# A change to a kernel

A Trainium2 kernel in raw Bass. Each change is traced through the code before it is run; then its result is given, and at the end why.

## The inputs

From the reference program:

~~~python
kernel_name = 'mk_hybrid_d4_jaxref_r8_c36e2b'
~~~

The reference program's inputs, by name, type and shape:

~~~text
L0_attn_a_hidden_states: float32 [2, 1024, 128]
L0_attn_a_Wq: float32 [128, 128]
L0_attn_a_Wk: float32 [128, 128]
L0_attn_a_Wv: float32 [128, 128]
L0_attn_a_Wb: float32 [4, 128]
L0_attn_a_conv_q_w: float32 [128, 4]
L0_attn_a_conv_k_w: float32 [128, 4]
L0_attn_a_conv_v_w: float32 [128, 4]
L0_attn_a_fir_short_filt: float32 [4, 32, 5]
L0_attn_a_fir_long_filt: float32 [4, 32, 64]
L0_attn_a_gate_W1: float32 [128, 144]
L0_attn_a_gate_b1: float32 [128]
L0_attn_a_gate_W2: float32 [4, 128]
L0_attn_a_gate_b2: float32 [4]
L0_attn_a_gate_copy_bias: float32 [4]
L0_attn_a_gate_log_temp: float32 [4]
L0_attn_a_o_norm_w: float32 [32]
L0_attn_a_Wo: float32 [128, 128]
L0_attn_b_W_in: float32 [512, 128]
L0_attn_b_conv_w: float32 [256, 4]
L0_attn_b_conv_b: float32 [256]
L0_attn_b_W_x: float32 [40, 256]
L0_attn_b_W_dt: float32 [256, 8]
L0_attn_b_b_dt: float32 [256]
L0_attn_b_A_log: float32 [256, 16]
L0_attn_b_D: float32 [256]
L0_attn_b_W_out: float32 [128, 256]
L0_ffn_ln_g: float32 [128]
L0_ffn_ln_b: float32 [128]
L0_ffn_abel_w: float32 [128, 128]
L0_ffn_abel_b: float32 [128]
L0_ffn_gate_w_moe: float32 [128, 8]
L0_ffn_gate_b_moe: float32 [8]
L0_ffn_w1: float32 [8, 128, 512]
L0_ffn_b1: float32 [8, 512]
L0_ffn_w2: float32 [8, 512, 128]
L0_ffn_b2: float32 [8, 128]
L0_ffn_gens: float32 [3, 128, 128]
L0_ffn_mix_w: float32 [256, 1]
L0_ffn_mix_b: float32 [1]
L1_attn_a_Wq: float32 [128, 128]
L1_attn_a_Wk: float32 [128, 128]
L1_attn_a_Wv: float32 [128, 128]
L1_attn_a_Wo: float32 [128, 128]
L1_attn_b_w_qk: float32 [128, 128]
L1_attn_b_w_v: float32 [128, 128]
L1_attn_b_w_out: float32 [128, 128]
L1_attn_b_b_out: float32 [128]
L1_attn_b_rotations: float32 [16, 8, 4]
L1_ffn_w1_w: float32 [512, 128]
L1_ffn_w1_s: float32 [512]
L1_ffn_w2_w: float32 [512, 128]
L1_ffn_w2_s: float32 [512]
L1_ffn_h1_w: float32 [512, 512]
L1_ffn_h1_s: float32 [512]
L1_ffn_h2_w: float32 [512, 512]
L1_ffn_h2_s: float32 [512]
L1_ffn_w3_w: float32 [128, 512]
L1_ffn_w3_s: float32 [128]
L2_attn_a_mu0: float32 [128]
L2_attn_a_W_x0: float32 [160, 128]
L2_attn_a_W_x2: float32 [128, 160]
L2_attn_a_x_bias: float32 [5, 128]
L2_attn_a_W_r: float32 [64, 128]
L2_attn_a_W_w1: float32 [64, 128]
L2_attn_a_W_w2: float32 [64, 64]
L2_attn_a_b_w2: float32 [64]
L2_attn_a_W_k: float32 [64, 128]
L2_attn_a_W_v: float32 [128, 128]
L2_attn_a_W_g: float32 [128, 128]
L2_attn_a_bonus: float32 [4, 16]
L2_attn_a_gn_weight: float32 [128]
L2_attn_a_gn_bias: float32 [128]
L2_attn_a_W_o: float32 [128, 128]
L2_attn_b_WQ: float32 [128, 128]
L2_attn_b_WK: float32 [128, 128]
L2_attn_b_WV: float32 [128, 128]
L2_ffn_router_w: float32 [128, 16]
L2_ffn_wg_r: float32 [16, 128, 32]
L2_ffn_wu_r: float32 [16, 128, 32]
L2_ffn_wd_r: float32 [16, 32, 128]
L2_ffn_wg_s: float32 [2, 128, 64]
L2_ffn_wu_s: float32 [2, 128, 64]
L2_ffn_wd_s: float32 [2, 64, 128]
L3_attn_a_queries_weight: float32 [128, 128]
L3_attn_b_Wq: float32 [128, 128]
L3_attn_b_bq: float32 [128]
L3_attn_b_Wk: float32 [128, 128]
L3_attn_b_bk: float32 [128]
L3_attn_b_Wv: float32 [128, 128]
L3_attn_b_bv: float32 [128]
L3_attn_b_Wo: float32 [128, 128]
L3_attn_b_bo: float32 [128]
L3_ffn_Wg: float32 [128, 8]
L3_ffn_W1: float32 [8, 128, 512]
L3_ffn_b1: float32 [8, 512]
L3_ffn_W2: float32 [8, 512, 128]
L3_ffn_b2: float32 [8, 128]
~~~

## The kernel

This version passes the check below. Parts that the changes do not touch are left out, as marked.

~~~python
from contextlib import ExitStack, contextmanager
import numpy as np
import concourse.bass as bass
from concourse import mybir
F32 = mybir.dt.float32
BF16 = mybir.dt.bfloat16
U32 = mybir.dt.uint32
ALU = mybir.AluOpType
ACT = mybir.ActivationFunctionType
AX = mybir.AxisListType
P = 128
D = 128
BATCH = 2
SEQ = 1024
NTOK = BATCH * SEQ
BLK = 512
# ... lines 17 to 49 left out
def blk(i, n=BLK):
    return slice(i * n, (i + 1) * n)
class Core:
    def __init__(self, nc):
        self.nc, self.W, self.buffers = nc, {}, 0
    def sbuf(self, scope, name, shape, dt=F32):
        self.buffers += 1
        return scope.enter_context(self.nc.sbuf_tensor(f"{name}_{self.buffers}", shape, dt))
def turned_spread(nc, out, cols, ident):
    return nc.tensor.matmul(out, cols, ident, start=True, stop=True)
def layernorm(k, src, dst, gain=None, shift=None, beside=None):
    nc, PS = k.nc, k.PS
    sq, rstd = k.lnA, k.rstd
    TB = BLK // P
    with stage(nc, "mean_ready", "centered", "squared", "var_ready", "std_ready", "rstd_ready", "spread_ready", "scaled", "pool_own") as (block, mean_ready, centered, squared, var_ready, std_ready, rstd_ready, spread_ready, scaled, pool_own):
# ... lines 65 to 69 left out
        def _(pe):
# ... lines 71 to 80 left out
            for b in range(NBLK):
                nc.tensor.matmul(PS[:, b, :], k.mean_mat[:, :], src[:, blk(b)], start=True, stop=True).then_inc(mean_ready, 1)
# ... lines 83 to 106 left out
        def _(dve):
            def center(b):
                dve.wait_ge(mean_ready, b + 1)
                nc.vector.tensor_tensor(dst[:, blk(b)], src[:, blk(b)], PS[:, b, :], ALU.subtract).then_inc(centered, 1)
# ... lines 111 to 226 left out
def experts(k, w1, b1, w2, b2, gT, func, acc, H, gb, tmp, tb):
    nc, PS = k.nc, k.PS
    E, C = 8, 4
    with stage(nc, "gate_spread", "gate_copied", "hid_ready", "hid_done", "out_ready", "out_used", "own_d") as (block, gate_spread, gate_copied, hid_ready, hid_done, out_ready, out_used, own_d):
# ... lines 231 to 253 left out
        def _(act):
            for e in range(E):
# ... lines 256 to 258 left out
                nc.scalar.activation(gb[:, e % 2, :], PS[:, 6 + e % 2, :], ACT.Identity).then_inc(gate_copied, 1)
# ... lines 260 to 279 left out
def l3_ffn(k):
    nc, PS, W = k.nc, k.PS, k.W
    E, C, ST = 8, 4, CAP // P
    with ExitStack() as st:
# ... lines 284 to 301 left out
        with stage(nc, "turned", "small_turned", "high_done", "rest_done", "mid_done", "low_done", "own_d") as (block, turned, small_turned, high_done, rest_done, mid_done, low_done, own_d):
# ... lines 303 to 314 left out
            def _(act):
                for b in range(NBLK):
                    act.wait_ge(turned, b + 1)
                    nc.scalar.activation(part(0, b), PS[:, b, :], ACT.Identity).then_inc(high_done, 1)
                for b in range(NBLK):
                    act.wait_ge(rest_done, b + 1)
                    nc.scalar.activation(part(1, b), rest[:, blk(b)], ACT.Identity).then_inc(mid_done, 1)
# ... lines 322 to 340 left out
        with stage(nc, "gather_made", "place_spread", "scatter_made", "x_ready", "x_copied", "gates_ready", "gates_done", "hid_ready", "hid_done",
# ... lines 342 to 406 left out
            def _(act):
                for e in range(E):
# ... lines 409 to 411 left out
                    nc.scalar.activation(XG[:, :], PS[:, 4, 0:CAP], ACT.Identity).then_inc(x_copied, 1)
# ... lines 413 to 418 left out
            def _(dve):
# ... lines 420 to 425 left out
                for e in range(E):
# ... lines 427 to 447 left out
                    nc.vector.tensor_tensor(Y[:, :, :], y, W["L3_ffn_b2"][:, e, :].unsqueeze(1).to_broadcast([P, ST, D]), ALU.add).then_inc(y_taken, 1)
# ... lines 449 to 460 left out
def expm_product(k):
    nc, PS, g = k.nc, k.PS, k.W["L0_ffn_gens"]
# ... lines 463 to 466 left out
    with ExitStack() as st:
# ... lines 468 to 475 left out
        with stage(nc, "g2_ready", "g2_copied", "g4_ready", "g4_copied", "g3_ready", "summed", "horner", "square_ready", "square_copied", "last_ready", "last_copied", "turn_ready", "turn_copied", "own_d") as (block, g2_ready, g2_copied, g4_ready, g4_copied, g3_ready, summed, horner, square_ready, square_copied, last_ready, last_copied, turn_ready, turn_copied, own_d):
# ... lines 477 to 512 left out
            def _(act):
                for s in range(2):
                    act.wait_ge(g2_ready, s + 1)
                    nc.scalar.activation(G2[:, s, :, :], triple(s), ACT.Identity).then_inc(g2_copied, 1)
                for s in range(2):
                    act.wait_ge(g4_ready, s + 1)
                    nc.scalar.activation(G4[:, s, :, :], triple(2 + s), ACT.Identity).then_inc(g4_copied, 1)
                for i in range(SQ - 1):
                    act.wait_ge(square_ready, 2 * i + 2)
                    nc.scalar.activation(T[(i + 1) % 2][:, 1, :, :], triple(2 + 2 * i + 1), ACT.Identity).then_inc(square_copied, 1)
            @block.vector
            def _(dve):
# ... lines 525 to 551 left out
                for h in range(2):
                    nc.vector.tensor_copy(k.mixm[:, h, :], k.W["L0_ffn_mix_w"][:, h:h + 1].to_broadcast([P, P])).then_inc(own_d, 1)
# ... lines 554 to 558 left out
    nc, PS, W = k.nc, k.PS, k.W
# ... lines 560 to 599 left out
    nc, PS, W = k.nc, k.PS, k.W
# ... lines 601 to 651 left out
    nc, PS, W = k.nc, k.PS, k.W
# ... lines 653 to 698 left out
HG = 4
NT = SEQ // P
# ... lines 701 to 705 left out
def head_attention(k, pre, causal):
    nc, PS, W = k.nc, k.PS, k.W
# ... lines 708 to 718 left out
    G1, G2, NX, UNITS = len(first), len(second), 12, 4 * BATCH
# ... lines 720 to 727 left out
    with ExitStack() as st:
# ... lines 729 to 740 left out
        STORED = [st.enter_context(nc.semaphore(f"at_stored{n}")) for n in range(4)]
        LOADED = [st.enter_context(nc.semaphore(f"at_loaded{n}")) for n in range(3)]
        LOWS = [st.enter_context(nc.semaphore(f"at_lows{n}")) for n in range(2)]
        LOWERED = [st.enter_context(nc.semaphore(f"at_lowered{n}")) for n in range(2)]
        with ExitStack() as early:
# ... lines 746 to 770 left out
            with stage(nc, "proj", "v_proj", "high_done", "rest_done", "mid_done", "low_done", "v_out", "own_d", "own_p", "rows_made") as (
# ... lines 772 to 786 left out
                def _(act):
                    def mid(m):
                        act.wait_ge(rest_done, m + 1)
                        nc.scalar.activation(CUT3[:, m % 4, 1, :], REST[:, m % 2, :], ACT.Identity).then_inc(mid_done, 1)
                    for m in range(2 * NBLK):
# ... lines 792 to 794 left out
                        nc.scalar.activation(CUT3[:, m % 4, 0, :], PS[:, m % 6, :], ACT.Identity, bias=0.0 if causal else W[pre + ("bk" if m % 2 else "bq")]).then_inc(high_done, 1)
# ... lines 796 to 799 left out
                def _(dve):
# ... lines 801 to 812 left out
                    def take_values(b):
                        dve.wait_ge(v_proj, b + 1)
                        src = PS[:, 6 + b % 2, :].rearrange("p (t h d) -> p t h d", t=HALF, h=16)
                        out = V1[:, HALF * b:HALF * b + HALF, :, 1:9]
                        if causal:
                            nc.vector.tensor_copy(out, src).then_inc(v_out, 1)
                        else:
                            bv = W[pre + "bv"].rearrange("p (h d) -> p h d", h=16).unsqueeze(1).to_broadcast([P, HALF, 16, 8])
                            nc.vector.tensor_tensor(out, src, bv, ALU.add).then_inc(v_out, 1)
# ... lines 822 to 864 left out
        with stage(nc, "rows_ready", "s_ready", "s_maxed", "padded", "m_turned", "own_d", "m_split", "st_ready", "exp_done", "pv_done",
# ... lines 866 to 868 left out
            MISC = 7
            @block.tensor
            def _(pe):
                used = {"m": 0, "n": 0, "g": 0, "y": 0}
                def free_misc(kind):
                    if used["m"]:
                        pe.wait_ge(m_split, used["m"])
                    if used["n"]:
                        pe.wait_ge(normed, used["n"])
                    if used["g"]:
                        pe.wait_ge(oc_done, used["g"])
                    if used["y"]:
                        pe.wait_ge(y_added, used["y"])
                    used[kind] += 1
                def score(u, x, g):
                    n = N1 * u + HG * x + g
                    i, c, e = first[x]
                    if x == 0 and g == 0:
                        pe.wait_ge(LOADED[u % 3], 16 * 12 * (u // 3 + 1))
                        if causal:
                            pe.wait_ge(rows_ready, u + 1)
# ... lines 890 to 918 left out
                def turn_maxima(u, h):
                    pe.wait_ge(padded, 2 * u + h + 1)
                    free_misc("m")
                    nc.tensor.transpose(PS[0:16, MISC, 0:P], NM[:, h, :, :].rearrange("p g i -> p (g i)"), k.ident[:, :]).then_inc(m_turned, 1)
# ... lines 923 to 934 left out
                def project(b, h):
                    free_misc("y")
                    nc.tensor.matmul(PS[:, MISC, :], W[pre + "Wo"], OC[:, h, :], start=True, stop=True).then_inc(y_ready, 1)
# ... lines 938 to 962 left out
            def _(act):
                def take_output(u, h):
# ... lines 965 to 967 left out
                    nc.scalar.activation(OT[:, h, :], PS[:, 6, :], ACT.Identity).then_inc(ot_done, 1)
                def take_gathered(b, h):
# ... lines 970 to 972 left out
                    nc.scalar.activation(OC[:, h, :], PS[:, MISC, :], ACT.Identity).then_inc(oc_done, 1)
# ... lines 974 to 991 left out
            if causal:
                @block.gpsimd
                def _(pool):
                    for u in range(UNITS):
# ... lines 996 to 998 left out
                        pool.tensor_copy(QX[96:102, u % 3, :, :], SLT[96:102, HG * r:HG * r + HG].unsqueeze(2).to_broadcast([6, HG, SEQ])).then_inc(rows_ready, 1)
            @block.sync
            def _(sp):
                def load(u):
                    heads, tokens = slice(HG * (u % 4), HG * (u % 4) + HG), blk(u // 4, SEQ)
# ... lines 1004 to 1008 left out
                    for n in range(3):
                        rows = slice(24 * n, 24 * n + 24)
                        sp.dma_start(QX[rows, u % 3, :, :], parts[0, heads, :, :, tokens].rearrange("g c d t -> (c d) g t")).then_inc(LOADED[u % 3], 16)
                        for c in range(3):
                            rows = slice(24 * n + 8 * c, 24 * n + 8 * c + 8)
                            sp.dma_start(KX[rows, u % 3, :, :], parts[1, heads, n, :, tokens].rearrange("g d t -> d g t")).then_inc(LOADED[u % 3], 16)
# ... lines 1015 to 1029 left out
            def _(dve):
# ... lines 1031 to 1056 left out
                def normalise(u, h):
# ... lines 1058 to 1063 left out
                    nc.vector.tensor_tensor(out, o[:, :, :, 1:9], RQ[:, h, :, :].unsqueeze(3).to_broadcast([P, HALF, HG, 8]), ALU.mult).then_inc(normed, 1)
                def add(b, h):
                    dve.wait_ge(y_ready, 2 * b + h + 1)
                    xb = k.X[:, SEQ * b + BLK * h:SEQ * b + BLK * h + BLK]
                    if causal:
                        nc.vector.tensor_tensor(xb, xb, PS[:, MISC, :], ALU.add).then_inc(y_added, 1)
                    else:
                        nc.vector.scalar_tensor_tensor(out=xb, in0=PS[:, MISC, :], scalar=W[pre + "bo"], in1=xb, op0=ALU.add, op1=ALU.add).then_inc(y_added, 1)
# ... lines 1072 to 1096 left out
def l2b(k):
    nc, PS, W = k.nc, k.PS, k.W
    with ExitStack() as st:
# ... lines 1100 to 1114 left out
        with nc.Fori(0, NTOK - SEQ + 1, SEQ) as tok:
            with stage(nc, "x_copied", "proj", "own_d", "own_a") as (block, x_copied, proj, own_d, own_a):
                @block.scalar
                def _(act):
                    nc.scalar.activation(XB[:, :], k.XN[:, bass.ds(tok, SEQ)], ACT.Identity).then_inc(x_copied, 1)
                    for n in range(2):
                        act.wait_ge(proj, 3 + n)
                        nc.scalar.activation(V[:, blk(n, 4), :], PS[:, 4 + n, :].rearrange("p (a b) -> p a b", b=P), ACT.Identity).then_inc(own_a, 1)
# ... lines 1123 to 1225 left out
def l3a(k):
    nc, PS, W = k.nc, k.PS, k.W
    with ExitStack() as st:
# ... lines 1229 to 1250 left out
        with stage(nc, "km_done", "proj", "q_done", "xm_done", "scored", "masked", "summed", "s_done", "out_ready", "added") as (block, km_done, proj, q_done, xm_done, scored, masked, summed, s_done, out_ready, added):
            @block.tensor
            def _(pe):
# ... lines 1254 to 1258 left out
                def scores(c):
# ... lines 1260 to 1263 left out
                    for s in range(4):
                        for g in range(4):
                            rows = slice(32 * g, 32 * g + 32)
# ... lines 1267 to 1275 left out
                def values(c):
                    pe.wait_ge(masked, 2 * c + 2)
                    pe.wait_ge(xm_done, c + 1)
                    for s in range(4):
                        for g in range(4):
                            rows = slice(32 * g, 32 * g + 32)
# ... lines 1282 to 1296 left out
            def _(act):
                def keys(b):
                    if b >= 2:
                        act.wait_ge(scored, 4 * (b - 1))
                    for s in range(4):
                        a = nc.scalar.activation(KM[:, b % 2, s, :], k.XN[:, blk(b)], ACT.Identity, scale=RMASK[:, s:s + 1])
                    a.then_inc(km_done, 1)
                keys(0)
                for c in range(NTILE):
                    act.wait_ge(proj, c + 1)
                    nc.scalar.activation(QC[:, c % 4, :], PS[:, 4 + c % 2, 0:P], ACT.Identity)
                    if c >= 4:
                        act.wait_ge(xm_done, c - 3)
                    nc.scalar.activation(XT[:, c % 4, :], PS[:, 4 + c % 2, P:2 * P], ACT.Identity).then_inc(q_done, 1)
# ... lines 1311 to 1313 left out
            def _(pool):
                for c in range(NTILE):
# ... lines 1316 to 1318 left out
                    pool.tensor_tensor(XM[:, c % 4, :, :], XT[:, c % 4, :].unsqueeze(1).to_broadcast([P, 4, P]), CMASK[:, :, :], ALU.mult).then_inc(xm_done, 1)
            @block.vector
            def _(dve):
                def mask(c):
# ... lines 1323 to 1325 left out
                    for g in (0, 2):
                        sc = PS[:, g:g + 2, :].rearrange("p g (s q) -> p g s q", q=P)
                        nc.vector.tensor_tensor(PT[:, c % 2, g:g + 2, :, :], sc, TRI[:, :].unsqueeze(1).unsqueeze(1).to_broadcast([P, 2, 4, P]), ALU.mult).then_inc(masked, 1)
# ... lines 1329 to 1350 left out
def l0b(k):
    nc, PS, W = k.nc, k.PS, k.W
    NS, R = 16, 8
    with ExitStack() as st:
# ... lines 1355 to 1380 left out
        with nc.Fori(0, NTOK - SEQ + 1, SEQ) as tok:
            with stage(nc, "u_ready", "z_ready", "u_done", "z_done", "conv_done", "uc_done", "own_d") as (block, u_ready, z_ready, u_done, z_done, conv_done, uc_done, own_d):
# ... lines 1383 to 1391 left out
                def _(act):
                    for n in range(4):
                        act.wait_ge(u_ready, n + 1)
                        nc.scalar.activation(U[:, n // 2, 3 + (n % 2) * BLK:3 + (n % 2 + 1) * BLK], PS[:, n, :], ACT.Identity).then_inc(u_done, 1)
# ... lines 1396 to 1463 left out
            with stage(nc, "b_ready", "c_ready", "b_copied", "a_done", "bu_done", "scanned", "hc_done", "y_added", "y_done") as (block, b_ready, c_ready, b_copied, a_done, bu_done, scanned, hc_done, y_added, y_done):
# ... lines 1465 to 1489 left out
                def _(act):
                    for n in range(NS):
# ... lines 1492 to 1494 left out
                        nc.scalar.activation(BS[:, n % 2, :], PS[:, 4:6, :].rearrange("p a b -> p (a b)"), ACT.Identity).then_inc(b_copied, 1)
# ... lines 1496 to 1549 left out
def l2a(k):
    nc, PS, W = k.nc, k.PS, k.W
    DK = 16
    pre = "L2_attn_a_"
    with ExitStack() as st:
# ... lines 1555 to 1580 left out
        with nc.Fori(0, NTOK - SEQ + 1, SEQ) as tok:
            with stage(nc, "x_done", "xx_done", "xp_ready", "xp_done", "mu_ready", "mu_used", "own_d") as (block, x_done, xx_done, xp_ready, xp_done, mu_ready, mu_used, own_d):
                @block.scalar
                def _(act):
                    nc.scalar.activation(XS[:, 1:], k.XN[:, bass.ds(tok, SEQ)], ACT.Identity).then_inc(x_done, 1)
# ... lines 1586 to 1602 left out
                def _(pe):
# ... lines 1604 to 1609 left out
                    for i in range(5):
                        if i >= 2:
                            pe.wait_ge(mu_used, i - 1)
                        q = slice(32 * i, 32 * i + 32) if i < 4 else slice(0, 32)
# ... lines 1614 to 1659 left out
            with stage(nc, "high_done", "rest_done", "mid_done", "low_done") as (block, high_done, rest_done, mid_done, low_done):
                @block.scalar
                def _(act):
                    for n in range(3):
                        nc.scalar.activation(HM[:, n, :], RKD[:, n, :], ACT.Identity).then_inc(high_done, 1)
                    for n in range(3):
                        act.wait_ge(rest_done, n + 1)
                        nc.scalar.activation(HM[64:P, n, :], RKD[64:P, n, :], ACT.Identity).then_inc(mid_done, 1)
# ... lines 1668 to 1750 left out
def l0a(k):
    nc, PS, W = k.nc, k.PS, k.W
# ... lines 1753 to 1757 left out
    with ExitStack() as st:
# ... lines 1759 to 1795 left out
        with stage(nc, "exp_done", "own_d") as (block, exp_done, own_d):
# ... lines 1797 to 1800 left out
            def _(dve):
                own = Link(dve, own_d)
                dve.wait_ge(exp_done, 1)
                nc.vector.tensor_copy(WBX[:, :, :], W[pre + "Wb"].unsqueeze(2).to_broadcast([P, 4, 32]))
                nc.vector.tensor_copy(W2X[:, :, :], W[pre + "W2"].unsqueeze(2).to_broadcast([P, 4, 32]))
# ... lines 1806 to 1818 left out
        with batches() as tok:
            with stage(nc, "p_ready", "in_done", "conv_done", "act_done", "beta_ready", "own_d") as (block, p_ready, in_done, conv_done, act_done, beta_ready, own_d):
# ... lines 1821 to 1830 left out
                def _(act):
                    for n in range(3):
                        act.wait_ge(p_ready, n + 1)
                        nc.scalar.activation(QI[n][:, PADC:], wide(2 * n), ACT.Identity).then_inc(in_done, 1)
# ... lines 1835 to 1851 left out
            with stage(nc, "squared", "sum_ready", "root_done", "own_d") as (block, squared, sum_ready, root_done, own_d):
                @block.scalar
                def _(act):
                    for n, src in enumerate((Q, KK)):
                        nc.scalar.activation((FS, FL)[n][:, :], src[:, :], ACT.Square).then_inc(squared, 1)
# ... lines 1857 to 1880 left out
            with ExitStack() as st2:
# ... lines 1882 to 1896 left out
                def chunk_pass(at, turn, matrices, state):
# ... lines 1898 to 1900 left out
                    with stage(nc, "spread_done", "prod", "taken", "ws_ready", "u_done", "o_ready", "ks_ready", "s_done", "o_taken", "window_done", "scaled", "added", "fir_done", "dve_taps") as (block, spread_done, prod, taken, ws_ready, u_done, o_ready, ks_ready, s_done, o_taken, window_done, scaled, added, fir_done, dve_taps):
# ... lines 1902 to 1915 left out
                        def _(dve):
# ... lines 1917 to 1934 left out
                            def m(x):
                                return x[:, :].unsqueeze(1).to_broadcast([P, GC, P])
                            if matrices:
                                hm = HMASK[:, :].unsqueeze(1).unsqueeze(3).to_broadcast([P, GC, 4, 32])
                                for dst, src in ((Kx, KK), (Kbx, KB), (Qx, Q), (Kbcx, KBC), (Kcx, KC)):
                                    v = src[:, bass.ds(at, STEP)].rearrange("p (c i) -> p c i", i=CH).unsqueeze(2).to_broadcast([P, GC, 4, 32])
# ... lines 1941 to 2017 left out
                        def _(act):
                            if matrices:
                                nc.scalar.activation(WIN[:, :], VP[:, bass.ds(at, PADL + STEP)], ACT.Identity).then_inc(window_done, 1)
                            for c in range(GC):
                                if matrices:
                                    for m in range(len(TAPS) * c // GC, len(TAPS) * (c + 1) // GC):
# ... lines 2024 to 2029 left out
                                        nc.scalar.activation(RING[:, m % RINGS, :], WIN[:, off:off + STEP], ACT.Identity, scale=w).then_inc(scaled, 1)
                                if state:
                                    act.wait_ge(o_ready, c + 1)
                                    nc.scalar.activation(OC[:, bass.ds(at - STEP + c * CH, CH)], PS[:, BO, 0:32], ACT.Identity).then_inc(o_taken, 1)
                            if state:
                                act.wait_ge(o_taken, GC)
                            if matrices:
                                act.wait_ge(added, 5)
                                nc.scalar.activation(FS[:, bass.ds(at, STEP)], YS[:, :], ACT.Identity).then_inc(fir_done, 1)
# ... lines 2039 to 2045 left out
            with ExitStack() as st2:
# ... lines 2047 to 2056 left out
                with nc.Fori(0, SEQ - BLK + 1, BLK) as tb:
# ... lines 2058 to 2098 left out
                    with stage(nc, "shifted", "exp_done", "mixed", "sq_done", "ms_ready", "rt_done", "o_done", "y_ready", "own_d") as (block, shifted, exp_done, mixed, sq_done, ms_ready, rt_done, o_done, y_ready, own_d):
                        @block.vector
                        def _(dve):
# ... lines 2102 to 2106 left out
                            nc.vector.tensor_tensor(LG[:, :, :], LG[:, :, :], MX[:, :].unsqueeze(1).to_broadcast([P, 4, BLK]), ALU.subtract).then_inc(shifted, 1)
# ... lines 2108 to 2111 left out
                            own(nc.vector.scalar_tensor_tensor(out=LG[:, :, :], in0=LG[:, :, :], scalar=1.0 - 4.0 * FLOOR, in1=MX[:, :].unsqueeze(1).to_broadcast([P, 4, BLK]), op0=ALU.mult, op1=ALU.mult))
# ... lines 2113 to 2136 left out
def l1b(k):
    nc, PS, W = k.nc, k.PS, k.W
    pre = "L1_attn_b_"
    NHEAD, NHASH, NBIN, HALF = 8, 8, 16, NT // 2
    ROUND = 1.5 * 2.0 ** 29
    UNITS, ITEMS, OWN_SLOTS = 2 * BATCH, HG * NT, 4
    MROW = 96
    with ExitStack() as st:
        def sb(n, shape, dt=F32):
# ... lines 2146 to 2152 stand in the diff
        BASEM, SELP, SUM8 = sb("ls_basem", [P, P]), sb("ls_selp", [P, 2, P], BF16), sb("ls_sum8", [P, 16], BF16)
        SHIFT = sb("ls_shift", [P, P], BF16)
        SELF, I200 = sb("ls_self", [P, P], BF16), sb("ls_i200", [P, P], BF16)
        PC, one, far = sb("ls_pc", [P, 14]), sb("ls_one", [P, 1]), sb("ls_far", [P, 1])
        MP = sb("ls_mp", [P, 2, 2, HG, HALF])
        MH, MR = sb("ls_mh", [16, 2, 3, P], BF16), sb("ls_mr", [16, P])
        RQ, base = sb("ls_rq", [P, 2, HALF, HG]), sb("ls_base", [P, 2])
        STORED = [st.enter_context(nc.semaphore(f"ls_stored{n}")) for n in range(4)]
# ... lines 2161 to 2167 stand in the diff
            tokens = blk(b, SEQ)
            for p, (qp, kp) in enumerate(PAIRS[16]):
                rows = slice(16 * p, 16 * p + 16)
                sp.dma_start(QX[rows, s, :, :], parts[0, qp, 64 * r:64 * r + 64, tokens].rearrange("(g d) t -> d g t", g=HG)).then_inc(LOADED[s], 16)
                sp.dma_start(KX[rows, s, :, :], parts[1, kp, 64 * r:64 * r + 64, tokens].rearrange("(g d) t -> d g t", g=HG)).then_inc(LOADED[s], 16)
        with ExitStack() as early:
# ... lines 2174 to 2183 left out
            def layer_constants(pool, own):
# ... lines 2185 to 2198 left out
                v = SELP[:, :, :].rearrange("p a (n b) -> p a n b", b=NBIN)
                own(pool.affine_select(out=v, in_=v, compare_op=ALU.is_ge, fill=0.0, base=0, pattern=[[-64, 2], [-8, 8], [0, NBIN]], channel_multiplier=1))
                own(pool.affine_select(out=v, in_=v, compare_op=ALU.is_ge, fill=0.0, base=7, pattern=[[64, 2], [8, 8], [0, NBIN]], channel_multiplier=-1))
# ... lines 2202 to 2206 left out
                v = SHIFT[:, :].rearrange("p (n b) -> p n b", b=NBIN)
# ... lines 2208 to 2214 left out
            with stage(nc, "q_ready", "q_done", "v_ready", "v_kept", "r_ready", "eq_done", "coded", "cd_done", "oh_done", "turned", "oht_kept", "squared", "sum_ready", "clamped", "root_done", "rk_done", "rk_wide", "spread_ready",
# ... lines 2216 to 2274 left out
                def _(act):
                    def take(b):
# ... lines 2277 to 2280 left out
                        nc.scalar.activation(QC[:, b % 2, :], PS[:, 0, :], ACT.Identity).then_inc(q_done, 1)
                    def high(m, src):
                        if m >= 4:
                            act.wait_ge(STORED[m % 4], 48)
                        nc.scalar.activation(CUT3[:, m % 4, 0, :], src, ACT.Identity).then_inc(high_done, 1)
                    def mid(m):
                        act.wait_ge(rest_done, m + 1)
                        nc.scalar.activation(CUT3[:, m % 4, 1, :], REST[:, m % 2, :], ACT.Identity).then_inc(mid_done, 1)
                    for T in range(NTILE + 4):
# ... lines 2290 to 2300 left out
                        if T < NTILE and T % HALF == 0:
                            high(2 * b, QC[:, b % 2, :])
                            act.wait_ge(v_ready, b + 1)
                            nc.scalar.activation(V1[:, HALF * b:HALF * b + HALF, :, 1:17].rearrange("p a h f -> p (a h) f"), PS[:, 1, :].rearrange("p (h f) -> p h f", f=16), ACT.Identity).then_inc(v_kept, 1)
# ... lines 2305 to 2309 left out
                        if T < NTILE and T % HALF == 2:
# ... lines 2311 to 2313 left out
                            nc.scalar.activation(RW[:, :].rearrange("p (a c) -> p a c", c=16), RK[:, :].unsqueeze(2).to_broadcast([P, 32, 16]), ACT.Identity).then_inc(rk_wide, 1)
# ... lines 2315 to 2320 left out
                        if 3 <= T < NTILE + 3:
                            act.wait_ge(turned, T - 2)
                            nc.scalar.activation(OHT[:, :, blk(T - 3, P)], PS[:, 4 + (T - 3) % 2, :].rearrange("p (a b) -> p a b", b=P), ACT.Relu, bias=one[:, 0:1]).then_inc(oht_kept, 1)
                    nc.scalar.activation(k.warm[:, 0:1], k.eps_col[:, 0:1], ACT.Exp)
                @block.gpsimd
                def _(pool):
                    w8 = W8[:, :].unsqueeze(1).to_broadcast([P, 64, 8])
# ... lines 2328 to 2330 left out
                    for T in range(NTILE + HALF):
# ... lines 2332 to 2334 left out
                        if 2 <= T < NTILE + 2:
# ... lines 2336 to 2338 left out
                            nc.gpsimd.tensor_tensor(OH[:, T % 2, :, :], EQ[:, (T - 2) % 3, :, :], CD[:, T % 2, :].unsqueeze(2).to_broadcast([P, 64, 8]), ALU.subtract).then_inc(oh_done, 1)
# ... lines 2340 to 2359 left out
                def _(dve):
                    own = Link(dve, own_d)
                    def rest(m, src):
# ... lines 2363 to 2365 left out
                        nc.vector.tensor_tensor(REST[:, m % 2, :], src, CUT3[:, m % 4, 0, :], ALU.subtract).then_inc(rest_done, 1)
                    rot = W[pre + "rot"].rearrange("p (n k) -> p n k", k=4).unsqueeze(1).to_broadcast([P, NHEAD, NHASH, 4])
                    hm = HM[:, :].unsqueeze(2).unsqueeze(3).to_broadcast([P, NHEAD, NHASH, 4])
# ... lines 2369 to 2377 left out
                    for T in range(NTILE + HALF):
                        b = T // HALF
                        if T < NTILE:
# ... lines 2381 to 2387 left out
                            nc.vector.tensor_tensor(EQ[:, T % 3, :, :], r, MX[:, T % 2, :].unsqueeze(2).to_broadcast([P, 64, 8]), ALU.is_equal).then_inc(eq_done, 1)
# ... lines 2389 to 2417 left out
        QH, KH = sb("ls_qh", [P, 2, HG, SEQ], BF16), sb("ls_kh", [P, 2, HG, SEQ], BF16)
# ... lines 2419 to 2421 left out
        spare = k.ffn_place[:, pack_columns(FFN_W["L1"]):]
        CUM, OT, OC = spare[:, 0:SEQ], spare[:, blk(2)], spare[:, blk(3)]
        ON = [a.rearrange("p (t n) -> p t n", n=P) for a in (spare[:, blk(4)], sb("ls_on", [P, BLK])[:, :])]
        with stage(nc, "scanned", "base_ready", "based", "val_done", "bin_ready", "rows_ready", "rows_done", "away", "kh_done", "shifted", "qh_done", "s_ready", "pen_done", "s_free", "m_turned", "m_split",
                   "st_ready", "hot_ready", "ct_ready", "exp_done", "p_done", "pv_done", "ot_done", "o_turned", "rec_done", "normed", "gathered", "oc_done", "y_ready", "y_added", "own_d") as (
# ... lines 2427 to 2433 stand in the diff
            def _(pe):
                misc = []
                def free_misc():
                    if misc:
                        pe.wait_ge(*misc.pop())
                def bases(u, pair, bank):
                    n = 2 * u + pair
                    pe.wait_ge(scanned, n + 1)
                    nc.tensor.matmul(PS[:, bank, 0:1], BASEM[:, :], CUM[:, SEQ - 1:SEQ], start=True, stop=True).then_inc(base_ready, 1)
                def bins(n, bank):
                    u, g, t = hashed(n)
                    pe.wait_ge(val_done, 2 * u + g // 2 + 1)
                    tokens = slice(SEQ * (u // 2) + BLK * t, SEQ * (u // 2) + BLK * t + BLK)
                    nc.tensor.matmul(PS[:, bank, :], SELP[:, g % 2, :], OHT[:, 2 * (u % 2) + g // 2, tokens], start=True, stop=True).then_inc(bin_ready, 1)
                def chunk_rows(u, step):
                    pair, t = step // 2, step % 2
                    free_misc()
                    pe.wait_ge(val_done, 2 * u + pair + 1)
                    tokens = slice(SEQ * (u // 2) + BLK * t, SEQ * (u // 2) + BLK * t + BLK)
                    nc.tensor.matmul(PS[0:16, MISC, :], SUM8[:, :], OHT[:, 2 * (u % 2) + pair, tokens], start=True, stop=True).then_inc(rows_ready, 1)
                    misc.append((rows_done, 4 * (u - 1) + step + 1))
                def neighbours(n, bank):
                    u, g, t = hashed(n)
                    pe.wait_ge(kh_done, n + 1)
                    nc.tensor.matmul(PS[:, bank, :], SHIFT[:, :], KH[:, u % 2, g, blk(t)], start=True, stop=True).then_inc(shifted, 1)
                def score(u, x):
                    i, g, s = x // HG, x % HG, u % 2
                    n = ITEMS * u + x
                    for t in range(2):
# ... lines 2463 to 2469 left out
                        nc.tensor.matmul(PS[:, 4 + m % 3, :], QH[:, s, g, blk(i, P)], KH[:, s, g, blk(t)], start=True, stop=True).then_inc(hot_ready, 1)
# ... lines 2471 to 2478 left out
                def turn_maxima(u, h):
                    free_misc()
                    pe.wait_ge(s_free, ITEMS * u + 16 * (h + 1))
                    misc.append((m_split, 2 * u + h + 1))
                    nc.tensor.transpose(PS[0:16, MISC, 0:P], MP[:, u % 2, h, :, :].rearrange("p g i -> p (g i)"), k.ident[:, :]).then_inc(m_turned, 1)
                def turn_output(u, h):
                    free_misc()
                    pe.wait_ge(ot_done, 2 * u + h + 1)
                    misc.append((normed, 2 * u + h + 1))
                    for t in range(HALF):
                        mm = nc.tensor.transpose(PS[:, MISC, blk(t, P)], OT[:, blk(t, P)], k.ident[:, :])
                    mm.then_inc(o_turned, 1)
                def gather(b, h):
                    free_misc()
                    pe.wait_ge(normed, 4 * b + 3 + h)
                    for t in range(HALF):
                        mm = nc.tensor.transpose(PS[:, MISC, blk(t, P)], ON[h][:, t, :], k.ident[:, :])
                    mm.then_inc(gathered, 1)
                    misc.append((oc_done, 2 * b + h + 1))
                def project(b, h):
                    free_misc()
                    nc.tensor.matmul(PS[:, MISC, :], W[pre + "Wo"], OC, start=True, stop=True).then_inc(y_ready, 1)
                    misc.append((y_added, 2 * b + h + 1))
                def score_turned(u, y):
# ... lines 2503 to 2520 left out
                    for e in range(2):
                        mm = nc.tensor.matmul(PS[:, 2 * (y % 2) + e, :], KH[:, s, g, blk(j2 + e, P)], QH[:, s, g, blk(h)], start=True, stop=True)
# ... lines 2523 to 2536 left out
                bases(0, 0, 4)
                for n in range(9):
                    if n == 2:
                        bases(0, 1, 5)
# ... lines 2541 to 2549 left out
                pe.wait_ge(based, 2)
                for u in range(UNITS):
# ... lines 2552 to 2554 left out
                    for x in range(ITEMS):
                        if x == 1 and u:
                            for e in range(2):
                                weighted(u - 1, ITEMS // HG - 1, e)
                        if x == 4 and u:
                            turn_output(u - 1, 1)
# ... lines 2561 to 2577 stand in the diff
                            project(0, y // 17)
                        if y == 20:
                            turn_output(u, 0)
                        if y > HG and y % 2:
                            weighted(u, y // HG - 1, y % HG // 2)
# ... lines 2583 to 2592 left out
            def _(act):
                def take_output(u, h):
                    act.wait_ge(pv_done, 8 * u + HG * h + HG)
                    if u or h:
                        act.wait_ge(o_turned, 2 * u + h)
                    nc.scalar.activation(OT, PS[:, VALUES, :], ACT.Identity).then_inc(ot_done, 1)
                def take_neighbours(n, bank):
# ... lines 2600 to 2605 stand in the diff
                        act.wait_ge(y_ready, 2 * b + h)
                    nc.scalar.activation(OC, PS[:, MISC, :], ACT.Identity).then_inc(oc_done, 1)
                for m in range(4):
                    act.wait_ge(STORED[m], 96)
                for n in range(8):
                    take_neighbours(n, 2 + n % 2)
                for u in range(UNITS):
                    for x in range(ITEMS):
# ... lines 2614 to 2616 left out
                        if x >= 4:
                            act.wait_ge(s_free, n - 3)
                        elif u:
                            act.wait_ge(pv_done, 8 * u - 1)
                        for t in range(2):
# ... lines 2622 to 2627 stand in the diff
                            act.wait_ge(pv_done, (n - SLOTS) // HG + 1)
                        if y < 4:
                            act.wait_ge(s_free, ITEMS * u + 28 + y + 1)
# ... lines 2631 to 2641 stand in the diff
                            take_output(u, 0)
                        if u == UNITS - 1 and y == 24:
                            take_gathered(1, 0)
                take_output(UNITS - 1, 1)
                take_gathered(1, 1)
            @block.gpsimd
# ... lines 2648 to 2654 stand in the diff
                        pool.wait_ge(away, 2 * n + 1)
                        nc.gpsimd.tensor_tensor(window, window, window, ALU.mult).then_inc(away, 1)
                        pool.wait_ge(away, 2 * n + 2)
                        nc.gpsimd.tensor_scalar(window, window, PC[:, 13:14], None, ALU.is_le).then_inc(qh_done, 1)
                        pool.wait_ge(qh_done, 8 + n + 1)
                        nc.gpsimd.tensor_scalar(own, own, PC[:, 10:11], None, ALU.is_equal).then_inc(kh_done, 1)
                        pool.wait_ge(kh_done, 8 + n + 1)
            @block.sync
            def _(sp):
                def lower(u, h):
                    sp.wait_ge(m_split, 2 * u + h + 1)
# ... lines 2666 to 2687 stand in the diff
                own = Link(dve, own_d)
                def scan(u, pair):
                    oh = OHT[:, 2 * (u % 2) + pair, blk(u // 2, SEQ)]
                    if u or pair:
                        dve.wait_ge(val_done, 2 * u + pair)
                    nc.vector.tensor_tensor_scan(CUM, one[:, 0:1].to_broadcast([P, SEQ]), oh, 0.0, ALU.mult, ALU.add).then_inc(scanned, 1)
                def place(u, pair, bank):
                    oh = OHT[:, 2 * (u % 2) + pair, blk(u // 2, SEQ)]
                    n = 2 * u + pair
                    dve.wait_ge(base_ready, n + 1)
                    dve.wait_ge(scanned, n + 1)
                    nc.vector.tensor_scalar(base[:, 0:1], PS[:, bank, 0:1], -32.5, None, ALU.add).then_inc(based, 1)
                    dve.wait_ge(based, n + 1)
                    own(nc.vector.tensor_scalar(CUM, CUM, base[:, 0:1], ROUND, ALU.add, ALU.add))
                    nc.vector.scalar_tensor_tensor(out=oh, in0=CUM, scalar=ROUND, in1=oh, op0=ALU.subtract, op1=ALU.mult).then_inc(val_done, 1)
                def own_chunks(n, bank):
                    u, g, t = hashed(n)
                    dve.wait_ge(bin_ready, n + 1)
                    nc.vector.tensor_scalar(KH[:, u % 2, g, blk(t)], PS[:, bank, :], PC[:, 10:11], None, ALU.is_equal).then_inc(kh_done, 1)
                def split(u, h):
# ... lines 2708 to 2710 left out
                    turned = PS[0:16, MISC, 0:P]
# ... lines 2712 to 2715 left out
                def normalise(u, h):
# ... lines 2717 to 2720 left out
                    o = PS[:, MISC, :].rearrange("p (t g d) -> p t g d", t=HALF, g=HG)
# ... lines 2722 to 2724 left out
                    nc.vector.tensor_tensor(out, o[:, :, :, 1:17], RQ[:, h, :, :].unsqueeze(3).to_broadcast([P, HALF, HG, 16]), ALU.mult).then_inc(normed, 1)
                def add(b, h):
                    dve.wait_ge(y_ready, 2 * b + h + 1)
                    xb = k.X[:, SEQ * b + BLK * h:SEQ * b + BLK * h + BLK]
                    nc.vector.scalar_tensor_tensor(out=xb, in0=PS[:, MISC, :], scalar=W[pre + "b_out"], in1=xb, op0=ALU.add, op1=ALU.add).then_inc(y_added, 1)
                scan(0, 0)
                place(0, 0, 4)
                for m in range(4):
                    dve.wait_ge(STORED[m], 96)
                scan(0, 1)
                for n in range(8):
                    if n == 2:
                        place(0, 1, 5)
                    own_chunks(n, n % 2)
                for u in range(UNITS):
                    for x in range(ITEMS):
                        if x == 4 and u:
# ... lines 2742 to 2754 stand in the diff
                        dve.wait_ge(exp_done, 2 * n + 2)
# ... lines 2756 to 2768 stand in the diff
                            normalise(u, 0)
                        if u == UNITS - 1 and y == 26:
                            add(1, 0)
                normalise(UNITS - 1, 1)
# ... lines 2773 to 2818 left out
def weight_views(k, place, group):
    at = 0
    for name, shape in group.items():
        ap = place[0:shape[0], at:at + columns(shape)]
# ... lines 2823 to 2828 left out
def load_ffn(k, layer):
    nc, n = k.nc, pack_columns(FFN_W[layer])
    with stage(nc) as (block,):
        @block.sync
        def _(sp):
            for c in range(LOAD_PARTS):
                part = slice(c * n // LOAD_PARTS, (c + 1) * n // LOAD_PARTS)
# ... lines 2836 to 2843 left out
def constants(k, st):
# ... lines 2845 to 2866 left out
    k.more.append(attention_constants)
# ... lines 2868 to 2886 left out
def program(nc, ins, out, first=0, last=16):
# ... lines 2888 to 2891 left out
    with ExitStack() as st:
# ... lines 2893 to 2896 left out
        k.PS = st.enter_context(nc.psum_tensor("PS", [P, 8, BLK], F32))
        k.ffn_loaded = st.enter_context(nc.semaphore("ffn_loaded"))
        small_loaded = st.enter_context(nc.semaphore("small_loaded"))
        places = {g: k.sbuf(st, "small_" + g, [P, pack_columns(group)]) for g, group in SMALL_W.items()}
        gens_loaded = st.enter_context(nc.semaphore("gens_loaded"))
# ... lines 2902 to 3023 left out
def kernel(**inputs):
# ... lines 3025 to 3028 left out
    ins = {n: nc.dram_tensor(f"in_{n}", a.shape, F32, kind="ExternalInput").ap() for n, a in arrays.items()}
    out = nc.dram_tensor("out_x", (D, NTOK), F32, kind="ExternalOutput").ap()
    program(nc, ins, out)
    r = run_bass_kernel_spmd(nc, [{f"in_{n}": a for n, a in arrays.items()}], core_ids=[0])
    return np.ascontiguousarray(r.results[0]["out_x"].T).reshape(BATCH, SEQ, D)
~~~

## The check

Each version is built for the chip and then run in the instruction-level simulator with its race detector on. The run must end, and the outputs must be finite and agree with the reference within bounds. A version can fail by a data race, a semaphore race, a deadlock, NaN or inf, wrong values, a read of memory that it has not written, or a refusal by the build. The simulator fills memory that was never written with NaN and refuses most reads of bytes that still belong to an earlier tile.

## Change 1, to the kernel above

~~~diff
--- before.py
+++ after.py
@@ -2146,7 +2146,7 @@
             return k.sbuf(st, n, shape, dt)
         parts = nc.dram_tensor("ls_parts", (2, 3, P, NTOK), BF16).ap()
         lows = nc.dram_tensor("ls_lows", (2, 3, HG, BLK), BF16).ap()
-        chunks = nc.dram_tensor("ls_chunks", (2, 16, SEQ), BF16).ap()
+        chunks = nc.dram_tensor("ls_chunks", (2 * BATCH, 2, 16, SEQ), BF16).ap()
         QX, KX = sb("ls_qx", [P, 2, HG, SEQ], BF16), sb("ls_kx", [P, 2, HG, SEQ], BF16)
         OHT = sb("ls_oht", [P, 4, NTOK], BF16)
         V1 = sb("ls_v1", [P, NTILE, NHEAD, 17])
@@ -2161,7 +2161,7 @@
         LOADED = [st.enter_context(nc.semaphore(f"ls_loaded{n}")) for n in range(2)]
         LOWS = [st.enter_context(nc.semaphore(f"ls_lows{n}")) for n in range(2)]
         CHUNKED = [st.enter_context(nc.semaphore(f"ls_chunked{n}")) for n in range(2)]
-        SPREAD = [st.enter_context(nc.semaphore(f"ls_spread{n}")) for n in range(2)]
+        SPREAD = [st.enter_context(nc.semaphore(f"ls_spread{n}")) for n in range(4)]
         LOWERED = [st.enter_context(nc.semaphore(f"ls_lowered{n}")) for n in range(2)]
         def load(sp, u):
             b, r, s = u // 2, u % 2, u % 2
@@ -2427,7 +2427,7 @@
                 block, scanned, base_ready, based, val_done, bin_ready, rows_ready, rows_done, away, kh_done, shifted, qh_done, s_ready, pen_done, s_free, m_turned, m_split,
                 st_ready, hot_ready, ct_ready, exp_done, p_done, pv_done, ot_done, o_turned, rec_done, normed, gathered, oc_done, y_ready, y_added, own_d):
             MISC, VALUES = 7, 6
-            CHUNK_STEPS = (6, 8, 16, 18)
+            CHUNK_STEPS, EARLY_STEPS = (6, 8, 16, 18), (6, 7, 12, 13)
             wide = lambda bank: PS[:, bank:bank + 2, :].rearrange("p a n -> p (a n)")
             hashed = lambda n: (n // 8, (n % 8) // 2, n % 2)
             @block.tensor
@@ -2561,17 +2561,24 @@
                         if x == 18:
                             turn_maxima(u, 0)
                         score(u, x)
+                        if u == 0:
+                            if x in (3, 9):
+                                free_misc()
+                                bases(1, x // 9, MISC)
+                                misc.append((based, 2 + x // 9 + 1))
+                            if x in EARLY_STEPS:
+                                chunk_rows(1, EARLY_STEPS.index(x))
                     for y in range(ITEMS):
                         score_turned(u, y)
                         if y == 1:
                             turn_maxima(u, 1)
-                        if u + 1 < UNITS:
+                        if u + 2 < UNITS:
                             if y in (3, 13):
                                 free_misc()
-                                bases(u + 1, y // 13, MISC)
-                                misc.append((based, 2 * u + 2 + y // 13 + 1))
+                                bases(u + 2, y // 13, MISC)
+                                misc.append((based, 2 * u + 4 + y // 13 + 1))
                             if y in CHUNK_STEPS:
-                                chunk_rows(u + 1, CHUNK_STEPS.index(y))
+                                chunk_rows(u + 2, CHUNK_STEPS.index(y))
                         if u == 2 and y in (4, 14):
                             gather(0, y // 14)
                         if u == 2 and y in (5, 17):
@@ -2600,6 +2607,11 @@
                     u, g, t = hashed(n)
                     act.wait_ge(shifted, n + 1)
                     nc.scalar.activation(QH[:, u % 2, g, blk(t)], PS[:, bank, :], ACT.Identity).then_inc(qh_done, 1)
+                def take_rows(u, step):
+                    n = 4 * (u - 1) + step
+                    act.wait_ge(rows_ready, n + 1)
+                    tokens = slice(SEQ * (u // 2) + BLK * (step % 2), SEQ * (u // 2) + BLK * (step % 2) + BLK)
+                    nc.scalar.activation(OHT[0:16, 2 * (u % 2) + step // 2, tokens], PS[0:16, MISC, :], ACT.Identity).then_inc(rows_done, 1)
                 def take_gathered(b, h):
                     act.wait_ge(gathered, 2 * b + h + 1)
                     if b or h:
@@ -2622,6 +2634,8 @@
                             m = 2 * n + t
                             act.wait_ge(hot_ready, m + 1)
                             nc.scalar.activation(PT[x % 4][:, blk(t)], PS[:, 4 + (2 * x + t) % 3, :], ACT.Relu, bias=far[:, 0:1], scale=NEG).then_inc(pen_done, 1)
+                        if u == 0 and x in EARLY_STEPS:
+                            take_rows(1, EARLY_STEPS.index(x))
                     for y in range(ITEMS):
                         n = ITEMS * u + y
                         if n >= SLOTS:
@@ -2631,11 +2645,8 @@
                         for e in range(2):
                             act.wait_ge(st_ready, 2 * n + e + 1)
                             nc.scalar.activation(PT[n % SLOTS][:, blk(e)], PS[:, 4 + e, :], ACT.Exp, scale=0.25).then_inc(exp_done, 1)
-                        if u + 1 < UNITS and y in CHUNK_STEPS:
-                            step = CHUNK_STEPS.index(y)
-                            act.wait_ge(rows_ready, 4 * u + step + 1)
-                            tokens = slice(SEQ * ((u + 1) // 2) + BLK * (step % 2), SEQ * ((u + 1) // 2) + BLK * (step % 2) + BLK)
-                            nc.scalar.activation(OHT[0:16, 2 * ((u + 1) % 2) + step // 2, tokens], PS[0:16, MISC, :], ACT.Identity).then_inc(rows_done, 1)
+                        if u + 2 < UNITS and y in CHUNK_STEPS:
+                            take_rows(u + 2, CHUNK_STEPS.index(y))
                         if u == 2 and y in (4, 14):
                             take_gathered(0, y // 14)
                         if y == 18:
@@ -2648,7 +2659,7 @@
             def _(pool):
                 for u in range(1, UNITS):
                     for g in range(HG):
-                        pool.wait_ge(SPREAD[g // 2], 32 * u)
+                        pool.wait_ge(SPREAD[2 * (u % 2) + g // 2], 32 * ((u - 1) // 2 + 1))
                         n = 4 * (u - 1) + g
                         own, window = KH[:, u % 2, g, :], QH[:, u % 2, g, :]
                         nc.gpsimd.tensor_scalar(window, own, PC[:, 12:13], None, ALU.subtract).then_inc(away, 1)
@@ -2666,22 +2677,27 @@
                     sp.dma_start(lows[h].rearrange("c g (i q) -> (g i) c q", q=P), MH[:, h, :, :]).then_inc(LOWS[h], 16)
                     sp.wait_ge(LOWS[h], 16 * (u + 1))
                     sp.dma_start(QX[MROW:MROW + 3, u % 2, :, blk(h)], lows[h]).then_inc(LOWERED[h], 16)
+                def store_chunks(u, pair):
+                    sp.wait_ge(rows_done, 4 * (u - 1) + 2 * pair + 2)
+                    sp.dma_start(chunks[u, pair], OHT[0:16, 2 * (u % 2) + pair, blk(u // 2, SEQ)]).then_inc(CHUNKED[pair], 16)
                 def spread_chunks(u, pair):
-                    sp.wait_ge(rows_done, 4 * (u - 1) + 2 * pair + 2)
-                    sp.dma_start(chunks[pair], OHT[0:16, 2 * (u % 2) + pair, blk(u // 2, SEQ)]).then_inc(CHUNKED[pair], 16)
                     sp.wait_ge(CHUNKED[pair], 16 * u)
                     for hh in range(2):
-                        src = chunks[pair, 8 * hh:8 * hh + 8, :].unsqueeze(1).to_broadcast([8, NBIN, SEQ])
-                        sp.dma_start(KH[:, u % 2, 2 * pair + hh, :], src).then_inc(SPREAD[pair], 16)
+                        src = chunks[u, pair, 8 * hh:8 * hh + 8, :].unsqueeze(1).to_broadcast([8, NBIN, SEQ])
+                        sp.dma_start(KH[:, u % 2, 2 * pair + hh, :], src).then_inc(SPREAD[2 * (u % 2) + pair], 16)
                 load(sp, 1)
+                for pair in range(2):
+                    store_chunks(1, pair)
+                    spread_chunks(1, pair)
                 for u in range(UNITS):
                     lower(u, 0)
                     lower(u, 1)
-                    if u + 1 < UNITS:
+                    if u + 2 < UNITS:
                         for pair in range(2):
-                            spread_chunks(u + 1, pair)
-                    if u + 2 < UNITS:
+                            store_chunks(u + 2, pair)
                         sp.wait_ge(p_done, ITEMS * (u + 1))
+                        for pair in range(2):
+                            spread_chunks(u + 2, pair)
                         load(sp, u + 2)
             @block.vector
             def _(dve):
@@ -2742,13 +2758,18 @@
                             normalise(u - 1, 1)
                         if x == 18:
                             split(u, 0)
+                        if u == 0:
+                            if x in (1, 7):
+                                scan(1, x // 7)
+                            if x in (4, 10):
+                                place(1, x // 10, MISC)
                         n, i, g = ITEMS * u + x, x // HG, x % HG
                         bank = 2 * (x % 2)
                         dve.wait_ge(s_ready, n + 1)
                         dve.wait_ge(pen_done, 2 * n + 2)
                         nc.vector.tensor_tensor_reduce(wide(bank), wide(bank), PT[x % 4], 1.0, -3e38, ALU.subtract, ALU.max, MP[:, u % 2, i // HALF, g, i % HALF:i % HALF + 1]).then_inc(s_free, 1)
-                    if u + 1 < UNITS:
-                        scan(u + 1, 0)
+                    if u + 2 < UNITS:
+                        scan(u + 2, 0)
                     for y in range(ITEMS):
                         n = ITEMS * u + y
                         dve.wait_ge(ct_ready, n + 1)
@@ -2756,13 +2777,13 @@
                         nc.vector.scalar_tensor_tensor(out=PT[n % SLOTS], in0=PT[n % SLOTS], scalar=3e38, in1=wide(2 * (y % 2)), op0=ALU.min, op1=ALU.mult).then_inc(p_done, 1)
                         if y == 1:
                             split(u, 1)
-                        if u + 1 < UNITS:
+                        if u + 2 < UNITS:
                             if y == 3:
-                                place(u + 1, 0, MISC)
+                                place(u + 2, 0, MISC)
                             if y == 11:
-                                scan(u + 1, 1)
+                                scan(u + 2, 1)
                             if y == 13:
-                                place(u + 1, 1, MISC)
+                                place(u + 2, 1, MISC)
                         if u == 2 and y in (5, 17):
                             add(0, y // 17)
                         if y == 20:
~~~

### Trace

1. Hunks in order.
- `chunks` becomes `(2 * BATCH, 2, 16, SEQ)`, one DRAM block per unit and pair.
- `SPREAD` grows from 2 to 4 semaphores.
- `EARLY_STEPS = (6, 7, 12, 13)` is added.
- PE: unit 1's `bases` and `chunk_rows` move into the x loop of u=0, and the y loop now serves u+2 (CUM, OHT, bank 7, `based`, `rows_done`).
- ACT: `take_rows` is a helper, called in the x loop of u=0 and in y loops for u+2.
- Pool: the wait becomes `SPREAD[2 * (u % 2) + g // 2]` at `32 * ((u - 1) // 2 + 1)`.
- SP: the store is split from the spread. Unit 1 goes before the loop, and unit u+2's spread goes behind the `p_done` wait.
- DVE: `scan`/`place` for unit 1 at x = 1, 4, 7, 10; the y loop serves u+2.

2. DRAM shapes. Units 1, 2 and 3 have blocks inside an extent of 4. `chunks[u, pair]` is [16, 1024], and the source `OHT[0:16, 2 * (u % 2) + pair, blk(u // 2, SEQ)]` is [16, 1024]. The spread reads 8 rows broadcast to [8, 16, 1024], which is 128 rows of 1024 for `KH[:, u % 2, 2 * pair + hh, :]`. Both rows 0:8 and 8:16 were stored. The destination names each element once, and only the source repeats.

3. Does OHT for u+2 collide with unit u? Unit 2 has slots 0 and 1, tokens 1024:2048; unit 0 has the same slots, tokens 0:1024. Units 1 and 3 split slots 2 and 3 the same way. No overlap. Within a unit, `chunk_rows` step 0 reads all 128 partitions of 512 tokens, then `take_rows` overwrites rows 0:16 of those tokens after `rows_ready`. Step 1 reads the other 512 tokens.

4. CUM on the first trip. `scan(1, 0)` at x=1 waits `val_done` 2, given by `place(0, 1)`, whose own wait on `base_ready` 2 covers the PE read of CUM. `scanned` becomes 3. PE after `score(0, 3)` runs `bases(1, 0, MISC)`, waits `scanned` 3, and gives `base_ready` 3. DVE at x=4 `place(1, 0, MISC)` waits 3 and 3, makes `based` 3 and `val_done` 3. PE's entry is `(based, 2 + 0 + 1)` = 3. Second pair: scan at x=7 waits 3; bases at x=9 is n=3; place at x=10 gives `based` 4 and `val_done` 4. The entry `2 + 9 // 9 + 1` is 4.
 Then `scan(2, 0)` after the x loop waits 4. At y=3 the entry is 2·0+4+0+1 = 5, matching n=4 in `place`. For u=1, y=13: 2+4+1+1 = 8, matching n=7. All counts agree.

5. Can the x loop deadlock? The waits at the head of `score` are in omitted lines, so its bank reuse is taken from the visible banks: score banks alternate by x, and the penalty bank is one of three.
 - DVE x=4 is held until PE passes x=3. Score 3 needs at most item 1's bank, and DVE has done items 0 to 3 without needing PE beyond 3.
 - PE x=6 calls `chunk_rows(1, 0)`: `based` 3 and `val_done` 3 come from DVE x=4. Score 6 itself needs item 4, behind that same place.
 - ACT x=6 finishes its `pen_done` pair, then waits `rows_ready` 1 from PE x=6. PE x=7 wants penalty banks that ACT evacuated by item 6, then `rows_done` 1.
 - PE x=9 waits `rows_done` 2 and `scanned` 4. DVE x=7 gives the latter with only its own `val_done` 3.
 - PE x=12 needs `based` 4 and `val_done` 4 from DVE x=10, whose `base_ready` 4 came at PE x=9. PE x=13 waits `rows_done` 3.
 - x=18: `turn_maxima` waits `rows_done` 4, given by ACT at x=13.
 No engine waits on a later place of another.

6. Bank 7. Each writer first calls `free_misc()`: bases are released by `based`, rows by `rows_done`, attached to the DVE or ACT reader itself. In `place` the PS read is the instruction that increments `based`, so a next PE write is ordered. For u=0 and 1 the y sequence 3, 6, 8, 13, 16, 18, 20 has the same places in all three engines. In u=2 the chunk work vanishes, leaving the gathers and projections consistent.

7. SP and semaphores. Before the loop: `rows_done` 2, store, `CHUNKED[0]` 16, spread; then `rows_done` 4, `CHUNKED[1]` 16. None of these needs `lower(0, 0)`, while that needs `m_split` 1 from x=18, later. In u=0: `store_chunks(2, pair)` waits 6 and 8; `take_rows(2, step)` waits `rows_ready` 4+step+1 and gives these in the y loop. Then `p_done` 32, spread with `CHUNKED` 32. In u=1: 10 and 12, `p_done` 64, `CHUNKED` 48. Each CHUNKED semaphore has one DMA in flight, because the previous total was waited for.

8. SPREAD totals. u=1 uses 2 and 3 at 32, u=2 uses 0 and 1 at 32, u=3 uses 2 and 3 at 64. Each total is two DMAs of 16 per unit. Could unit 3's increments meet the wait for unit 1? They follow `p_done` 64, which the visible flow puts behind unit 1's use of KH made by Pool, and the wait at 32 already needs both earlier DMAs in full. It cannot be met by a mix.

9. Does the early spread into `KH[:, 1]` overwrite live bytes? `KH[:, 0]` belongs to unit 0. The memory may be that of the `early` scope, whose CUT3 stores could still be in flight. ACT waits `STORED[m]` 96 for all m before `take_neighbours`, and its later `rows_done` is what SP waits for. So the DMA and Pool both follow those stores.

10. Could Pool's earlier increments mix with DVE's on `kh_done` or ACT's on `qh_done`? DVE's eight `own_chunks` precede `place(1, 0)`, and ACT's eight `take_neighbours` precede `take_rows(1, 0)`. Both precede `rows_done` 2, hence the first SPREAD. Pool starts at 8 on each, so 8+n+1 holds.

11. `KH[:, 0]` for unit 2. Its readers include `score_turned(0, y)`, which also reads `QH[:, 0]`. SP waits `p_done` 32; DVE's item 31 waits `ct_ready` 32, which the turned KH·QH product feeds. Pool rewrites QH only after this spread. Unit 1 works on slot 1 meanwhile, so Pool's delayed preparation of unit 2 has a whole unit to finish without a circular wait. Unit 3 after `p_done` 64 is the same for slot 1.

12. Legality: the ACT read of PSUM partitions 0:16 into a bf16 SBUF tile and the PE matmuls into bank 7 keep their operands. Two more semaphores stand against the 256 on the core, of which some are reserved; SBUF does not grow.

13. Weighing: counts, banks and buffer reuse close. The riskiest new access is the spread of unit u+2 into the KH slot of unit u, closed by `sp.wait_ge(p_done, ITEMS * (u + 1))`; next is the early write of `KH[:, 1]`, closed by `take_rows` after the STORED waits. What remains is the omitted waits in `score`. The forecast is a pass.

Verdict before the run: it passes the check (chance of passing: 88 in 100).

### Result

The version passed the check. It also gave the right result on a Trainium2 chip.

## Why change 1 passed

A near version failed with a semaphore race:

~~~text
SemaphoreRace: SP (I-15867) increments semaphore 124:ls_spread0 from 32 to 48 and is not ordered after Pool (I-15724)'s wait for it >= 32, which can be met by SP (I-15846) (incremented it to 16), SP (I-15847) (incremented it to 32) and also by SP (I-15847) (incremented it to 32) and this update: on hardware the wait may pass after either.
~~~

From that version to this one:

~~~diff
--- before.py
+++ after.py
@@ -2162,5 +2162,5 @@
         LOWS = [st.enter_context(nc.semaphore(f"ls_lows{n}")) for n in range(2)]
         CHUNKED = [st.enter_context(nc.semaphore(f"ls_chunked{n}")) for n in range(2)]
-        SPREAD = [st.enter_context(nc.semaphore(f"ls_spread{n}")) for n in range(2)]
+        SPREAD = [st.enter_context(nc.semaphore(f"ls_spread{n}")) for n in range(4)]
         LOWERED = [st.enter_context(nc.semaphore(f"ls_lowered{n}")) for n in range(2)]
         def load(sp, u):
@@ -2660,5 +2660,5 @@
                 for u in range(1, UNITS):
                     for g in range(HG):
-                        pool.wait_ge(SPREAD[g // 2], 32 * u)
+                        pool.wait_ge(SPREAD[2 * (u % 2) + g // 2], 32 * ((u - 1) // 2 + 1))
                         n = 4 * (u - 1) + g
                         own, window = KH[:, u % 2, g, :], QH[:, u % 2, g, :]
@@ -2685,5 +2685,5 @@
                     for hh in range(2):
                         src = chunks[u, pair, 8 * hh:8 * hh + 8, :].unsqueeze(1).to_broadcast([8, NBIN, SEQ])
-                        sp.dma_start(KH[:, u % 2, 2 * pair + hh, :], src).then_inc(SPREAD[pair], 16)
+                        sp.dma_start(KH[:, u % 2, 2 * pair + hh, :], src).then_inc(SPREAD[2 * (u % 2) + pair], 16)
                 load(sp, 1)
                 for pair in range(2):
~~~

The place that could most easily have broken is Pool's wait for unit 1's spread while unit 2's spread is issued. SP issues the latter after `sp.wait_ge(p_done, ITEMS * (u + 1))` with u=0. That shows that DVE has finished unit 0's last turned item, and says nothing of Pool's unit 1 wait.

In the near version both units used `SPREAD[pair]`. Pool waited for 32, meant as unit 1's two DMAs. The message says the wait can be met by the increments to 16 and 32, or by the increment to 32 and unit 2's first one, which goes from 32 to 48. `KH[:, 1]` could then be used half loaded.

The rule comes from the message, and the Trainium skill's DMA page gives the same ground: two DMAs in flight on one semaphore can fill each other's count.

Here `.then_inc(SPREAD[2 * (u % 2) + pair], 16)` gives unit 2 semaphores 0 and 1, and units 1 and 3 semaphores 2 and 3. Unit 3 reuses unit 1's only after `p_done` 64, given by DVE at unit 1's last turned item, which needs the KH that Pool made after its wait. PE's wait for that KH is in left-out lines; the clean race check supports it. Pool's targets follow: 32, 32, 64.

The stated chip run gave the right result.

The trace in hindsight. The forecast was right. Step 8 decided it: semaphores by slot, and unit 3 held behind `p_done` 64. Its second reason is false: "the wait at 32 already needs both earlier DMAs in full". The near run shows a wait for 32 that one earlier DMA and a later one can meet; only the ordering excludes the mix. Step 8 also never asked why unit 2 needs its own pair, and step 13 ranked the KH overwrite first instead. The recounted targets, `based` 3 to 8, `rows_done` 6, 8, 10, 12 and SPREAD 32, 32, 64, hold. Steps 5, 8 and 11 lean on left-out waits of PE; the pass settles those doubts for the checker.

To carry over. When DMAs are issued a unit further ahead, check for each shared completion semaphore that the later unit's increments are ordered after the consumer's wait for the earlier unit, or after the increments which that wait counts; a wait on a unit before that one does not order them.
